# A change to a kernel

A Trainium2 kernel in Tile for eight cores. Each change is traced through the code before it is run; then its result is given, and at the end why.

## The inputs

From the reference program:

~~~python
kernel_name = 'mk_vit_tower_d1_tok_img768_r4_e442e7'
~~~

The reference program's inputs, by name, type and shape, before any split over the cores:

~~~text
x: bfloat16 [64, 3, 224, 224]
L0_tok_W: bfloat16 [192, 768]
L0_tok_b: bfloat16 [192]
L0_attn_qkv_w: bfloat16 [576, 192]
L0_attn_qkv_b: bfloat16 [576]
L0_attn_ln_g: bfloat16 [192]
L0_attn_ln_b: bfloat16 [192]
L0_ffn_W1: bfloat16 [8, 768, 192]
L0_ffn_b1: bfloat16 [8, 768]
L0_ffn_W2: bfloat16 [8, 192, 768]
L0_ffn_b2: bfloat16 [8, 192]
L0_ffn_Wr1: bfloat16 [192, 192]
L0_ffn_br1: bfloat16 [192]
L0_ffn_Wr2: bfloat16 [8, 192]
L0_ffn_br2: bfloat16 [8]
~~~

## The kernel

This version passes the check below.

~~~python
import contextlib
import itertools
import concourse.bass as bass
from concourse import mybir
from concourse.masks import make_identity
from concourse.replica_groups import get_cc_xor_peer_info
BF = mybir.dt.bfloat16
F32 = mybir.dt.float32
I32 = mybir.dt.int32
U32 = mybir.dt.uint32
ACTF = mybir.ActivationFunctionType
ALU = mybir.AluOpType
AX = mybir.AxisListType
CORES = ("core_a", "core_b", "hbm")
RG = [list(range(8))]
NB = 8
NT = 196
H2 = 98
D = 192
NE = 8
CAP = NB * NT
UNIT = 256
NU = 20
ROW = 196
NA = 4
NF = 14
EPS = 1e-5
BIG = float(1 << 20)
def input_shard_spec():
    return {
        "x": (CORES, None, None, None),
        "L0_ffn_W1": (CORES, None, None),
        "L0_ffn_b1": (CORES, None),
        "L0_ffn_W2": (CORES, None, None),
    }
def kernel(tc, ins, outs):
    nc = tc.nc
    V, S, G, T = nc.vector, nc.scalar, nc.gpsimd, nc.tensor
    out = outs[0]
    st, st0 = contextlib.ExitStack(), contextlib.ExitStack()
    with tc.sbuf_pool(name="const", bufs=1) as cp, st0, st:
        up = st0.enter_context(tc.sbuf_pool(name="unit", bufs=4))
        ps2 = st.enter_context(tc.psum_pool(name="ps2", bufs=2))
        ps1 = st.enter_context(tc.psum_pool(name="ps1", bufs=3))
        psa = st.enter_context(tc.psum_pool(name="psa", bufs=1))
        ap = st.enter_context(tc.sbuf_pool(name="attn", bufs=1))
        wp = st.enter_context(tc.sbuf_pool(name="work", bufs=2))
        def P2(dt=F32):
            return ps2.tile([128, 2, 512 if dt == F32 else 1024], dt, name="p2" + ("f" if dt == F32 else "b"), tag="p2")
        def P1(dt=F32):
            return ps1.tile([128, 512 if dt == F32 else 1024], dt, name="p1" + ("f" if dt == F32 else "b"), tag="p1")
        flip = [0]
        def evac(dst, src):
            flip[0] ^= 1
            if flip[0]:
                S.copy(dst, src)
            else:
                V.tensor_copy(dst, src)
        xv = ins["x"].rearrange("b c (hp ph) w -> (b c hp) (ph w)", ph=16)
        xt = [wp.tile([84, 16 * 224], BF, name=f"x{i}", tag="x", bufs=3) for i in range(4)]
        def bc(ap1d, p, n):
            return ap1d.rearrange("(o n) -> o n", o=1).broadcast_to([p, n])
        def row(nm):
            return ins[nm].rearrange("(o n) -> o n", o=1)
        S.preload_act_table_set("natural_log_exp_and_others")
        wt_raw = ap.tile([96, 2, 768], BF, name="wt_raw", tag="s2")
        nc.scalar.dma_start(wt_raw[:], ins["L0_tok_W"].rearrange("(a p) f -> p a f", p=96))
        for hh in range(2):
            nc.sync.dma_start(xt[0][:, hh * 1792:(hh + 1) * 1792], xv[0:84, hh * 1792:(hh + 1) * 1792])
        qkv_raw = ap.tile([96, 6, 192], BF, name="qkv_raw", tag="s3")
        nc.scalar.dma_start(qkv_raw[:], ins["L0_attn_qkv_w"].rearrange("(a p) f -> p a f", p=96))
        tokb = ap.tile([H2, 192], BF, name="tokb")
        nc.sync.dma_start(tokb[:], bc(ins["L0_tok_b"], H2, 192))
        rows = cp.tile([8, 256], BF, name="rows")
        V.memset(rows[:], 0.0)
        qbr = cp.tile([3, 2, 64], BF, name="qbr")
        nc.sync.dma_start(qbr[:], ins["L0_attn_qkv_b"][0:384].rearrange("(s m f) -> m s f", s=2, m=3))
        nc.sync.dma_start(rows[0:1, 0:192], row("L0_attn_ln_g"))
        nc.sync.dma_start(rows[1:2, 0:192], row("L0_attn_ln_b"))
        nc.sync.dma_start(xt[1][:], xv[84:168, :])
        nc.sync.dma_start(rows[2:3, 0:192], row("L0_ffn_br1"))
        bvb = cp.tile([H2, 192], BF, name="bvb")
        nc.sync.dma_start(bvb[:], bc(ins["L0_attn_qkv_b"][384:576], H2, 192))
        w1_raw = ap.tile([128, 6, 192], BF, name="w1_raw")
        nc.sync.dma_start(w1_raw[:], ins["L0_ffn_W1"].rearrange("e (a p) d -> p (e a) d", p=128))
        nc.sync.dma_start(xt[2][:], xv[168:252, :])
        w2_raw = ap.tile([96, 2, 768], BF, name="w2_raw", tag="s2")
        nc.sync.dma_start(w2_raw[:], ins["L0_ffn_W2"].rearrange("e (a p) f -> p (e a) f", p=96))
        wr1_raw = ap.tile([96, 2, 192], BF, name="wr1_raw")
        nc.sync.dma_start(wr1_raw[:], ins["L0_ffn_Wr1"].rearrange("(a p) d -> p a d", p=96))
        wr2_raw = ap.tile([8, 192], BF, name="wr2_raw")
        nc.sync.dma_start(wr2_raw[:], ins["L0_ffn_Wr2"][:, :])
        br2b = cp.tile([H2, 8], BF, name="br2b")
        nc.sync.dma_start(br2b[:], bc(ins["L0_ffn_br2"], H2, 8))
        nc.sync.dma_start(xt[3][:], xv[252:336, :])
        ident = cp.tile([128, 128], BF, name="ident")
        make_identity(nc, ident[:])
        epsb = {}
        for nm, val in (("a", EPS * EPS), ("b", EPS)):
            t = cp.tile([128, 1], F32, name="eps" + nm)
            V.memset(t[:], val)
            epsb[nm] = t
        onesf = cp.tile([128, 128], BF, name="onesf")
        V.memset(onesf[:], 1.0)
        run = cp.tile([128, 8], F32, name="run")
        V.memset(run[:], 0.0)
        PTW = 2 * 392 + 32
        pts = []
        for i in range(4):
            t = cp.tile([H2, PTW], BF, name=f"pt{i}")
            V.memset(t[:, 784:PTW], 0.0)
            pts.append(t)
        tts, vas, bufn = [], [], [0]
        for i in range(3):
            t = cp.tile([128, 2, 2, 198], BF, name=f"tt{i}")
            V.memset(t[:, :, :, 0:198:197], 0.0)
            tts.append(t)
            t = cp.tile([H2, 2, 2, 12, 17], BF, name=f"va{i}")
            V.memset(t[:, :, :, :, 16:17], 1.0)
            vas.append(t)
        wqk = cp.tile([128, 3, 2, 384], BF, name="wqk")
        V.memset(wqk[:], 0.0)
        wvv = cp.tile([128, 2, 192], BF, name="wvv")
        V.memset(wvv[:], 0.0)
        h0 = cp.tile([H2, 16, 192], F32, name="h0")
        h = cp.tile([H2, 16, 192], F32, name="h")
        recs = cp.tile([H2, 8, 24], F32, name="recs")
        yb = cp.tile([H2, 16, 2, ROW], BF, name="yb")
        xs = nc.dram_tensor("xs_rows", [NE * CAP + UNIT, ROW], BF)
        yt = nc.dram_tensor("yt_rows", [2 * CAP, D], BF)
        w1a = cp.tile([97, 8, 1536], BF, name="w1a")
        w2a = cp.tile([128, 8, 1152], BF, name="w2a")
        b2z = cp.tile([128, 8, 192], BF, name="b2z")
        ones1 = cp.tile([128, 128], BF, name="ones1")
        ltri = cp.tile([H2, H2], BF, name="ltri")
        iota8 = cp.tile([H2, 8], F32, name="iota8")
        iotau = cp.tile([128, NU], F32, name="iotau")
        iotas = cp.tile([128, 2], F32, name="iotas")
        iotak = cp.tile([128, 8], F32, name="iotak")
        ebase = cp.tile([128, 8], F32, name="ebase")
        xus = [cp.tile([97, 2, UNIT], BF, name=f"xu{i}") for i in range(4)]
        def late_constants():
            G.iota(iota8[:], [[1, 8]], base=0, channel_multiplier=0, allow_small_or_imprecise_dtypes=True)
            G.iota(ebase[:], [[CAP, 8]], base=0, channel_multiplier=0, allow_small_or_imprecise_dtypes=True)
            G.affine_select(out=ltri[:], in_=onesf[0:H2, 0:H2], pattern=[[1, H2]], compare_op=ALU.is_gt, fill=0.0,
                            base=0, channel_multiplier=-1)
            G.iota(yb[:].bitcast(I32)[:, :, :, 96:97].rearrange("p a b o -> p a (b o)"), [[2 * H2, 16], [1, 2]], base=0, channel_multiplier=2)
            G.memset(yb[:, :, :, 195:196], 0.0)
            zt = cp.tile([128, 4 * ROW], BF, name="zt")
            V.memset(zt[:], 0.0)
            xz = xs[:, :].rearrange("(q p a b) f -> q p a (b f)", q=5, p=128, b=4)
            for q in range(5):
                nc.sync.dma_start(xz[q], zt[:].unsqueeze(1).broadcast_to([128, 5, 4 * ROW]))
            yield
            G.iota(iotau[:], [[1, NU]], base=0, channel_multiplier=0, allow_small_or_imprecise_dtypes=True)
            G.iota(iotas[:], [[128, 2]], base=0, channel_multiplier=1, allow_small_or_imprecise_dtypes=True)
            G.iota(iotak[:], [[UNIT, 8]], base=0, channel_multiplier=0, allow_small_or_imprecise_dtypes=True)
            V.memset(b2z[:], 0.0)
            nc.sync.dma_start(b2z[0:1, :, :], ins["L0_ffn_b2"].rearrange("(o e) d -> o e d", o=1))
            G.memset(ones1[:], 0.0)
            G.memset(ones1[0:1, :], 1.0)
            for t in xus:
                G.memset(t[96:97, :, :], 1.0)
            yield
        SYNC = mybir.DependencyInfo(mybir.DependencyClass.Sync, mybir.DependencyReason.DATA)
        scat, early = {}, []
        def scatter(key, **kw):
            i = G.indirect_dma_start(in_offset=None, **kw)
            for j in scat.setdefault(key, []):
                tc.declare_no_dep(i.ins, j.ins, reason="disjoint rows")
            if key == "xs":
                for j in early:
                    tc.declare_no_dep(i.ins, j.ins, reason="rows of earlier pairs")
            scat[key].append(i)
        def after_scatters(key, inst):
            for j in scat[key]:
                tc.add_manual_dep(inst.ins, j.ins.name, SYNC, reason="rows of every scatter")
        tokw = ap.tile([128, 3, 2, 192], BF, name="tokw")
        wt_re = ap.tile([96, 2, 3, 2, 128], BF, name="wt_re", tag="s1")
        for a in range(2):
            for t3 in range(3):
                src = wt_raw[:, a, t3 * 256:(t3 + 1) * 256].rearrange("p (pw q) -> p q pw", pw=16)
                dst = wt_re[:, a, t3].rearrange("p hf (ph pw) -> p (hf ph) pw", pw=16)
                (S.copy if a else V.tensor_copy)(dst, src)
        for t3 in range(3):
            p = P1(BF)
            for hf in range(2):
                for a in range(2):
                    T.transpose(p[:, (hf * 2 + a) * 96:(hf * 2 + a + 1) * 96], wt_re[:, a, t3, hf, :], ident[0:96, 0:96])
            evac(tokw[:, t3].rearrange("p a b -> p (a b)"), p[:, 0:384])
        cols = cp.tile([128, 2, 8], F32, name="cols")
        brc = cp.tile([96, 2, 8], F32, name="brc")
        qkb = cp.tile([128, 2, 2, 3], F32, name="qkb")
        def prepare_qkv():
            V.tensor_copy(rows[:, 192:256], rows[:, 128:192])
            p = P1(BF)
            for c in range(2):
                T.transpose(p[:, c * 8:c * 8 + 8], rows[:, c * 128:(c + 1) * 128], ident[0:8, 0:8])
                T.transpose(p[0:96, 16 + c * 8:24 + c * 8], rows[:, c * 96:(c + 1) * 96], ident[0:8, 0:8])
            V.tensor_copy(cols[:].rearrange("p a b -> p (a b)"), p[:, 0:16])
            V.tensor_copy(brc[:].rearrange("p a b -> p (a b)"), p[0:96, 16:32])
            dup = wp.tile([96, 6, 128], BF, name="dup", bufs=1)
            V.tensor_copy(dup[:].rearrange("p a (r j) -> p a r j", r=2),
                          qkv_raw[:, :, 128:192].unsqueeze(2).broadcast_to([96, 6, 2, 64]))
            for blk in range(6):
                p = P1(BF)
                T.transpose(p[:, 0:96], qkv_raw[:, blk, 0:128], ident[0:96, 0:96])
                T.transpose(p[:, 96:192], dup[:, blk, :], ident[0:96, 0:96])
                if blk < 4:
                    s, hb = blk // 2, (blk % 2) * 6
                    dst = wqk[:, :, s, :].rearrange("p k (h r j) -> p k h r j", h=12, r=2)[:, :, hb:hb + 6]
                    src = p[:, 0:192].rearrange("p (c h j) -> p c h j", c=2, h=6)
                    sa, sb = (0.3, -0.05) if s == 0 else (1.0, 1.0)
                    S.mul(dst[:, 0, :, 0, :], src[:, 0], sa)
                    V.tensor_scalar_mul(dst[:, 2, :, 1, :], src[:, 0], sb)
                    S.mul(dst[0:64, 1, :, 0, :], src[0:64, 1], sa)
                    V.tensor_scalar_mul(dst[64:128, 1, :, 1, :], src[64:128, 1], sb)
                else:
                    V.tensor_copy(wvv[:, 0, (blk - 4) * 96:(blk - 3) * 96], p[:, 0:96])
                    V.tensor_copy(wvv[0:64, 1, (blk - 4) * 96:(blk - 3) * 96], p[0:64, 96:192])
            for s in range(2):
                t = cp.tile([3, 2, 4, 2, 16], BF, name=f"qbs{s}")
                src = qbr[:, s, :].rearrange("m (h j) -> m h j", h=4)
                sa, sb = (0.3, -0.05) if s == 0 else (1.0, 1.0)
                V.tensor_scalar_mul(t[:, 0, :, 0, :], src, sa)
                V.tensor_scalar_mul(t[:, 0, :, 1, :], src, 3.0 * sb)
                V.memset(t[:, 1, :, 0, :], 0.0)
                V.tensor_scalar_mul(t[:, 1, :, 1, :], src, -sb)
                p = P1(BF)
                for r in range(2):
                    T.transpose(p[:, r * 4:r * 4 + 3], t[:, r].rearrange("p a b c -> p (a b c)"), ident[0:3, 0:3])
                V.tensor_copy(qkb[:, s], p[:, 0:8].rearrange("p (a b) -> p a b", a=2)[:, :, 0:3])
        def prepare_late():
            pass
        wr1 = cp.tile([96, 2, 192], BF, name="wr1")
        wr2 = cp.tile([96, 2, 8], BF, name="wr2")
        def experts():
            w1m = ap.tile([97, 2, 768], BF, name="w1m", tag="s1")
            w2m = ap.tile([128, 6, 192], BF, name="w2m", tag="s3")
            V.memset(w1m[96:97, 1, :], 0.0)
            nc.sync.dma_start(w1m[96:97, 0, :], ins["L0_ffn_b1"][:, :])
            for dc in range(2):
                p = P1(BF)
                for a in range(6):
                    T.transpose(p[0:96, a * 128:(a + 1) * 128], w1_raw[:, a, dc * 96:(dc + 1) * 96], ident[:])
                S.copy(w1m[0:96, dc], p[0:96, 0:768])
                yield
            for q in range(2):
                p = P1(BF)
                for f in range(3):
                    for a in range(2):
                        fc = q * 3 + f
                        T.transpose(p[:, f * 192 + a * 96:f * 192 + (a + 1) * 96], w2_raw[:, a, fc * 128:(fc + 1) * 128], ident[0:96, 0:96])
                V.tensor_copy(w2m[:, q * 3:(q + 1) * 3].rearrange("p f d -> p (f d)"), p[:, 0:576])
                yield
            p = P1(BF)
            for dc in range(2):
                for a in range(2):
                    T.transpose(p[0:96, (dc * 2 + a) * 96:(dc * 2 + a + 1) * 96], wr1_raw[:, a, dc * 96:(dc + 1) * 96], ident[0:96, 0:96])
            V.tensor_copy(wr1[:].rearrange("p a b -> p (a b)"), p[0:96, 0:384])
            p = P1(BF)
            for dc in range(2):
                T.transpose(p[0:96, dc * 8:dc * 8 + 8], wr2_raw[:, dc * 96:(dc + 1) * 96], ident[0:8, 0:8])
            V.tensor_copy(wr2[:].rearrange("p a b -> p (a b)"), p[0:96, 0:16])
            yield
            gather["ctx"] = tc.collective(replica_groups=RG, shared_outs=[w1a[:], w2a[:]], sems=1)
            cc = gather["cc"] = gather["ctx"].__enter__()
            gather["n"] = cc.remote_dma_broadcast_einops(w1a[:], w1m[:].rearrange("p a b -> p (a b)"), remote_sem=cc.sems[0], repeat="R p f -> S p R f")
            gather["n"] += cc.remote_dma_broadcast_einops(w2a[:], w2m[:].rearrange("p a b -> p (a b)"), remote_sem=cc.sems[0], repeat="R p f -> S p R f")
            yield
        def experts_wait():
            cc = gather["cc"]
            cc.wait_inc(cc.sems[0], gather["n"], acquire=[w1a[:], w2a[:]])
            gather["ctx"].__exit__(None, None, None)
            yield
        gather = {}
        def rstd_of(mv, n, scale, bias, nm):
            r = wp.tile([H2, n], F32, name="rs" + nm)
            S.activation(r[:], mv[:, :, 1], ACTF.Ln, bias=epsb[nm][0:H2, :], scale=scale)
            S.activation(r[:], r[:], ACTF.Exp, scale=-0.5)
            return r
        ptn = [0]
        def stage_tok(pr):
            xT = wp.tile([128, 2, 2, 588], BF, name="xT", bufs=1)
            xr = wp.tile([84, 14, 2, 128], BF, name="xr", bufs=1)
            for hf in range(2):
                sx = xt[pr][:, hf * 1792:(hf + 1) * 1792].rearrange("p (ph wp pw) -> p wp ph pw", ph=8, wp=14)
                dx = xr[:, :, hf, :].rearrange("p wp (ph pw) -> p wp ph pw", pw=16)
                for b in range(2):
                    (G if pr else V).tensor_copy(dx[:, 7 * b:7 * b + 7], sx[:, 7 * b:7 * b + 7])
            yield
            for hf in range(2):
                dst = xT[:, hf].rearrange("p i (r b w) -> p b (i r) w", b=2, w=7)
                for b in range(2):
                    p = P1(BF)
                    for w in range(7):
                        T.transpose(p[:, w * 84:(w + 1) * 84], xr[:, b * 7 + w, hf, :], ident[0:84, 0:84])
                    (V.tensor_copy if b and hf else S.copy)(dst[:, b], p[:, 0:588].rearrange("p (w r) -> p r w", w=7))
                    yield
            for im in range(2):
                p = P1()
                pv = p[0:H2, 0:384].rearrange("p (c e) -> p c e", c=2)
                for c in range(2):
                    for k in range(6):
                        hf, t3 = k // 3, k % 3
                        lhsT = xT[:, hf, im, :].rearrange("p (n c t) -> p c t n", t=3, c=2)[:, c, t3, :]
                        T.matmul(pv[:, c], lhsT=lhsT, rhs=tokw[:, t3, hf, :], start=(k == 0), stop=(k == 5))
                    if c == 0:
                        yield
                ci = (2 * pr + im) * 2
                V.tensor_add(h0[:, ci:ci + 2, :], pv, tokb[:].unsqueeze(1).broadcast_to([H2, 2, 192]))
                yield
        def ln_stats(x, ci, n):
            st = wp.tile([H2, n, 6], F32, name="st")
            mv = wp.tile([H2, n, 2], F32, name="mv")
            for c in range(n):
                V.bn_stats(st[:, c, :], x[:, ci + c, :])
                V.bn_aggr(mv[:, c, :], st[:, c, :])
            return mv
        def stage_qkv(pr, res, i0=0, ni=2):
            ci, n = pr * 4 + 2 * i0, 2 * ni
            mv = ln_stats(h0, ci, n)
            rs = rstd_of(mv, n, 1.0 + EPS, EPS * EPS, "a")
            yield
            z = wp.tile([H2, n, 256], BF, name="z", bufs=1)
            nb = wp.tile([H2, n], F32, name="nb")
            V.tensor_scalar_mul(nb[:], mv[:, :, 0], -1.0)
            V.tensor_tensor(nb[:], nb[:], rs[:], ALU.mult)
            for c in range(n):
                S.activation(z[:, c, 0:192], h0[:, ci + c, :], ACTF.Identity, bias=nb[:, c:c + 1], scale=rs[:, c:c + 1])
                V.tensor_copy(z[:, c, 192:256], z[:, c, 128:192])
            slot = bufn[0] % 3
            bufn[0] += 1
            tt = tts[slot][:, :, 0:ni]
            yield
            p = P1(BF)
            pv = p[:, 0:392 * ni].rearrange("p (k i c n) -> p k i c n", k=2, i=ni, c=2)
            for c in range(n):
                for k in range(2):
                    T.transpose(pv[:, k, c // 2, c % 2, :], z[:, c, k * 128:(k + 1) * 128], ident[0:H2, 0:H2])
            tv = tt[:, :, :, 1:197].rearrange("p k i (n c) -> p k i c n", c=2)
            S.activation(tv[:, 0], pv[:, 0], ACTF.Identity, bias=cols[:, 0, 1:2], scale=cols[:, 0, 0:1])
            V.tensor_scalar(tv[:, 1], pv[:, 1], cols[:, 1, 0:1], cols[:, 1, 1:2], ALU.mult, ALU.add)
            yield
            va = vas[slot]
            for im in range(ni):
                p = P1()
                pv = p[0:H2, 0:384].rearrange("p (c e) -> p c e", c=2)
                for c in range(2):
                    for k in range(2):
                        T.matmul(pv[:, c], lhsT=tt[:, k, im, 1 + c:197:2] if c == 0 else tt[:, k, im, 2:198:2], rhs=wvv[:, k, :], start=(k == 0), stop=(k == 1))
                V.tensor_tensor(va[:, im, :, :, 0:16], pv.rearrange("p c (h j) -> p c h j", h=12),
                                bvb[:].rearrange("p (h j) -> p h j", h=12).unsqueeze(1).broadcast_to([H2, 2, 12, 16]), ALU.add)
                yield
            sh = wp.tile([128, 2, ni, 196], BF, name="sh", bufs=1)
            bx = wp.tile([128, ni, 196], BF, name="bx")
            V.tensor_tensor(sh[:], tt[:, :, :, 0:196], tt[:, :, :, 2:198], ALU.add)
            V.tensor_tensor(tt[64:128, 1, :, 1:197], sh[64:128, 1], tt[64:128, 1, :, 1:197], ALU.add)
            V.tensor_tensor(bx[:], sh[:, 0], tt[:, 0, :, 1:197], ALU.add)
            yield
            qk = wp.tile([128, 2, 3, ni, 196], BF, name="qk")
            for m in range(3):
                for s in range(2):
                    p = P1()
                    mv3 = (tt[:, 0, :, 1:197], tt[:, 1, :, 1:197], bx[:])
                    for k in range(3):
                        T.matmul(p[:, 0:196 * ni].rearrange("p (i n) -> p i n", i=ni), lhsT=wqk[:, k, s, m * 128:(m + 1) * 128], rhs=mv3[k], start=(k == 0), stop=(k == 2))
                    dv = qk[:, s, m].rearrange("p i (c n) -> p i c n", c=2)
                    sv = p[:, 0:196 * ni].rearrange("p (i n c) -> p i c n", i=ni, c=2)
                    if s == 0:
                        S.activation(dv, sv, ACTF.Identity, bias=qkb[:, s, 0, m:m + 1])
                    else:
                        V.tensor_scalar_add(dv, sv, qkb[:, s, 0, m:m + 1])
                    if s == 0:
                        yield
                e = qk[:, :, m, :, 0:196:195]
                V.tensor_tensor(e, e, qkb[:, :, 1, m:m + 1].unsqueeze(3).broadcast_to([128, 2, ni, 2]), ALU.add)
                yield
            for i in range(ni):
                res[(pr, i0 + i)] = (qk[:, 0, :, i, :], qk[:, 1, :, i, :], va[:, i])
        def stage_attn(pr, res, ims=(0, 1), exact=False):
            for im in ims:
                qt, kt, va = res[(pr, im)]
                av = psa.tile([128, 512], F32, name="av")
                avv = av[:, 0:408].rearrange("p (n h j) -> p n h j", n=2, h=12)
                prev = None
                def values(g, pt):
                    for hh in range(2):
                        hd = g * 2 + hh
                        for n in range(2):
                            for mc in range(2):
                                o = hh * 392 + mc * 196 + n * H2
                                T.matmul(avv[:, n, hd, :], lhsT=pt[:, o:o + 128], rhs=va[:, mc, hd, :], start=(mc == 0), stop=(mc == 1))
                for g in range(6):
                    m, r0 = g // 2, (g % 2) * 64
                    pt = pts[ptn[0] % 4]
                    ptn[0] += 1
                    sp = P2()
                    for hh in range(2):
                        r = r0 + hh * 32
                        a, b = (qt, kt) if exact else (kt, qt)
                        for mc in range(2):
                            T.matmul(sp[0:H2, hh, mc * 196:(mc + 1) * 196], lhsT=a[r:r + 32, m, mc * H2:(mc + 1) * H2],
                                     rhs=b[r:r + 32, m, :], start=True, stop=True, tile_position=(r, 0))
                    if not exact:
                        S.activation(pt[:, 0:784].rearrange("p (h n) -> p h n", h=2), sp[0:H2, :, 0:392], ACTF.Exp)
                    else:
                        sv = sp[0:H2, :, 0:392].rearrange("p h (n m) -> p h n m", n=2)
                        nm = wp.tile([H2, 2, 2], F32, name="nm")
                        V.tensor_reduce(nm[:], sv, AX.X, ALU.max)
                        V.tensor_scalar_mul(nm[:], nm[:], -1.0)
                        pn = wp.tile([H2, 2, 2, 196], BF, name="pn", bufs=1)
                        for hh in range(2):
                            for n in range(2):
                                S.activation(pn[:, hh, n], sv[:, hh, n], ACTF.Exp, bias=nm[:, hh, n:n + 1])
                        pp = P1(BF)
                        for hh in range(2):
                            for mc in range(2):
                                for n in range(2):
                                    o = hh * 392 + mc * 196 + n * H2
                                    T.transpose(pp[0:H2, o:o + H2], pn[:, hh, n, mc * H2:(mc + 1) * H2], ident[0:H2, 0:H2])
                        V.tensor_copy(pt[:, 0:784], pp[0:H2, 0:784])
                    if prev:
                        values(*prev)
                    prev = (g, pt)
                    yield
                values(*prev)
                rec = recs[:, 2 * pr + im].rearrange("p (n h) -> p n h", n=2)
                V.reciprocal(rec, avv[0:H2, :, :, 16])
                o = wp.tile([H2, 2, 12, 16], F32, name="o")
                V.tensor_tensor(o[:], avv[0:H2, :, :, 0:16], rec.unsqueeze(3).broadcast_to([H2, 2, 12, 16]), ALU.mult)
                ci = (2 * pr + im) * 2
                V.tensor_tensor(h[:, ci:ci + 2, :], h0[:, ci:ci + 2, :], o[:].rearrange("p n h j -> p n (h j)"), ALU.add)
                yield
        def stage_route(ci, n, res):
            mv = ln_stats(h, ci, n)
            rs = rstd_of(mv, n, 1.0, EPS, "b")
            yield
            nb = wp.tile([H2, n], F32, name="nb")
            V.tensor_scalar_mul(nb[:], mv[:, :, 0], -1.0)
            V.tensor_tensor(nb[:], nb[:], rs[:], ALU.mult)
            for c in range(n):
                hv = h[:, ci + c, :].unsqueeze(1).broadcast_to([H2, 2, 192])
                if c % 2:
                    S.activation(yb[:, ci + c, :, 0:192], hv, ACTF.Identity, bias=nb[:, c:c + 1], scale=rs[:, c:c + 1])
                else:
                    V.tensor_scalar(yb[:, ci + c, :, 0:192], hv, mv[:, c, 0:1], rs[:, c:c + 1], ALU.subtract, ALU.mult)
            yield
            p = P1(BF)
            pv = p[0:96, 0:196 * n].rearrange("p (k n) -> p k n", k=2)
            for c in range(n):
                for k in range(2):
                    T.transpose(pv[:, k, c * H2:(c + 1) * H2], yb[:, ci + c, 0, k * 96:(k + 1) * 96], ident[0:H2, 0:H2])
            yT = wp.tile([96, 2, H2 * n], BF, name="yT")
            S.copy(yT[:, 0], pv[:, 0])
            V.tensor_copy(yT[:, 1], pv[:, 1])
            yield
            rT = wp.tile([96, 2, H2 * n], BF, name="rT")
            for m in range(2):
                p = P1()
                for k in range(2):
                    T.matmul(p[0:96, 0:H2 * n], lhsT=wr1[:, k, m * 96:(m + 1) * 96], rhs=yT[:, k, :], start=(k == 0), stop=(k == 1))
                if m == 0:
                    S.activation(rT[:, m], p[0:96, 0:H2 * n], ACTF.Relu, bias=brc[:, m, 2:3])
                else:
                    V.tensor_scalar(rT[:, m], p[0:96, 0:H2 * n], brc[:, m, 2:3], 0.0, ALU.add, ALU.max)
                yield
            p = P1()
            pv = p[0:H2, 0:8 * n].rearrange("p (c e) -> p c e", c=n)
            for c in range(n):
                for k in range(2):
                    T.matmul(pv[:, c], lhsT=rT[:, k, c * H2:(c + 1) * H2], rhs=wr2[:, k, :], start=(k == 0), stop=(k == 1))
            sc = wp.tile([H2, n, 8], F32, name="sc")
            V.tensor_tensor(sc[:], pv, br2b[:].unsqueeze(1).broadcast_to([H2, n, 8]), ALU.add)
            mx = wp.tile([H2, n, 8], F32, name="mx")
            ix = wp.tile([H2, n, 8], U32, name="ix")
            for c in range(n):
                V.max(mx[:, c, :], sc[:, c, :])
                V.max_index(ix[:, c, :], mx[:, c, :], sc[:, c, :])
            ixf = wp.tile([H2, 2, n], F32, name="ixf")
            V.tensor_copy(ixf[:], ix[:, :, 0:2].rearrange("p c k -> p k c"))
            oh = wp.tile([H2, 2 * n, 8], F32, name="oh")
            V.tensor_tensor(oh[:], iota8[:].unsqueeze(1).broadcast_to([H2, 2 * n, 8]),
                            ixf[:].rearrange("p k c -> p (k c)").unsqueeze(2).broadcast_to([H2, 2 * n, 8]), ALU.is_equal)
            mk = wp.tile([H2, n, 8], BF, name="mk")
            V.tensor_tensor(mk[:], oh[:, 0:n, :], oh[:, n:2 * n, :], ALU.add)
            yield
            pr_ = P1()
            rk = pr_[0:H2, 0:8 * n]
            T.matmul(rk, lhsT=ltri[:], rhs=mk[:].rearrange("p c e -> p (c e)"), start=True, stop=False)
            for j in range(1, n):
                T.matmul(pr_[0:H2, 8 * j:8 * n], lhsT=onesf[0:H2, 0:H2], rhs=mk[:, 0:n - j, :].rearrange("p c e -> p (c e)"),
                         start=False, stop=(j == n - 1))
            tot = P1()
            for c in range(n):
                T.matmul(tot[:, 0:8], lhsT=onesf[0:H2, :], rhs=mk[:, c, :], start=(c == 0), stop=(c == n - 1))
            yield
            base = wp.tile([H2, 8], F32, name="base")
            V.tensor_tensor(base[:], run[0:H2, :], ebase[0:H2, :], ALU.add)
            pos = wp.tile([H2, n, 8], F32, name="pos")
            V.tensor_tensor(pos[:], rk.rearrange("p (c e) -> p c e", c=n), base[:].unsqueeze(1).broadcast_to([H2, n, 8]), ALU.add)
            V.tensor_tensor(run[:], run[:], tot[:, 0:8], ALU.add)
            for k in range(2):
                V.tensor_tensor(oh[:, n * k:n * k + n, :], oh[:, n * k:n * k + n, :], pos[:], ALU.mult)
            pf = wp.tile([H2, 2 * n], F32, name="pf")
            V.tensor_reduce(pf[:], oh[:], AX.X, ALU.add)
            pi = wp.tile([H2, 2 * n], U32, name="pi", bufs=4)
            V.tensor_copy(pi[:], pf[:])
            d = wp.tile([H2, n], F32, name="d")
            V.tensor_tensor(d[:], mx[:, :, 1], mx[:, :, 0], ALU.subtract)
            S.activation(d[:], d[:], ACTF.Exp)
            w = wp.tile([H2, 2, n], F32, name="w")
            V.tensor_scalar_add(w[:, 0], d[:], 1.0)
            V.reciprocal(w[:, 0], w[:, 0])
            V.tensor_tensor(w[:, 1], w[:, 0], d[:], ALU.mult)
            V.tensor_copy(yb[:, ci:ci + n, :, 194], w[:].rearrange("p k c -> p c k"))
            res[ci] = pi
            yield
        def stage_scatter(ci, n, res, key="xs"):
            pi = res[ci]
            for c in range(n):
                for k in range(2):
                    scatter(key, out=xs[:, :], out_offset=bass.IndirectOffsetOnAxis(ap=pi[:, k * n + c:k * n + c + 1], axis=0),
                                         in_=yb[:, ci + c, k, :], bounds_check=NE * CAP - 1, oob_is_err=False)
                yield
        inv, meta = [], []
        for i, n in enumerate((NA, NU)):
            inv.append(cp.tile([128, n, 2], I32, name=f"inv{i}"))
            meta.append(cp.tile([1, 2, n], I32, name=f"meta{i}"))
        nui = cp.tile([1, 1], I32, name="nui")
        taken = cp.tile([128, 8], F32, name="taken")
        V.memset(taken[:], 0.0)
        def plan_units(w):
            N = (NA, NU)[w]
            def tmp(nm, *shape):
                return wp.tile(list(shape), F32, name=nm, bufs=1)
            cmp_, ue, uc, ucx = tmp("cmp", 128, 8, 7), tmp("ue", 128, 8), tmp("uc", 128, 8), tmp("ucx", 128, 8)
            left, first, gr, gl = tmp("left", 128, 8), tmp("first", 128, 8), tmp("gr", 128, 8), tmp("gl", 128, 8)
            lim = iotak[:, 1 - w:8 - w].unsqueeze(1).broadcast_to([128, 8, 7])
            if w == 0:
                left, first = run, ebase
            else:
                V.scalar_tensor_tensor(left[:], in0=taken[:], scalar=-float(UNIT), in1=run[:], op0=ALU.mult, op1=ALU.add)
            V.tensor_tensor(cmp_[:], left[:].unsqueeze(2).broadcast_to([128, 8, 7]), lim, ALU.is_gt if w else ALU.is_ge)
            V.tensor_reduce(ue[:], cmp_[:], AX.X, ALU.add)
            V.tensor_tensor_scan(uc[:], onesf[:, 0:8], ue[:], 0.0, ALU.mult, ALU.add)
            V.tensor_tensor(ucx[:], uc[:], ue[:], ALU.subtract)
            if w == 0:
                V.tensor_scalar_min(uc[:], uc[:], float(NA))
                V.tensor_scalar_min(ucx[:], ucx[:], float(NA))
                V.tensor_tensor(taken[:], uc[:], ucx[:], ALU.subtract)
            else:
                V.scalar_tensor_tensor(first[:], in0=taken[:], scalar=float(UNIT), in1=ebase[:], op0=ALU.mult, op1=ALU.add)
            iu = iotau[:, 0:N].unsqueeze(2).broadcast_to([128, N, 8])
            def by_unit(t):
                return t[:].unsqueeze(1).broadcast_to([128, N, 8])
            c1, c2, c3 = (tmp(nm, 128, NU, 8)[:, 0:N] for nm in ("c1", "c2", "c3"))
            et, ct, ft = (tmp(nm, 128, NU)[:, 0:N] for nm in ("et", "ct", "ft"))
            V.tensor_tensor(c1, by_unit(uc), iu, ALU.is_le)
            V.tensor_tensor(c3, by_unit(ucx), iu, ALU.is_le)
            V.scalar_tensor_tensor(gr[:], in0=ucx[:], scalar=-float(UNIT), in1=first[:], op0=ALU.mult, op1=ALU.add)
            V.tensor_tensor(c3, c3, c1, ALU.subtract)
            V.tensor_tensor(c2[0:1], c3[0:1], by_unit(gr)[0:1], ALU.mult)
            V.tensor_reduce(ft[0:1], c2[0:1], AX.X, ALU.add)
            V.scalar_tensor_tensor(meta[w][:, 1, :], in0=iotau[0:1, 0:N], scalar=float(UNIT), in1=ft[0:1], op0=ALU.mult, op1=ALU.add)
            V.tensor_reduce(et, c1, AX.X, ALU.add)
            V.scalar_tensor_tensor(gl[:], in0=ucx[:], scalar=float(UNIT), in1=left[:], op0=ALU.mult, op1=ALU.add)
            V.tensor_scalar_min(meta[w][:, 0, :], et[0:1], 7.0)
            V.tensor_tensor(c2, c3, by_unit(gl), ALU.mult)
            V.tensor_reduce(ct, c2, AX.X, ALU.add)
            V.scalar_tensor_tensor(ct, in0=iotau[:, 0:N], scalar=-float(UNIT), in1=ct, op0=ALU.mult, op1=ALU.add)
            invf = tmp("invf", 128, NU, 2)[:, 0:N]
            V.tensor_tensor(invf, iotas[:].unsqueeze(1).broadcast_to([128, N, 2]), ct.unsqueeze(2).broadcast_to([128, N, 2]), ALU.is_ge)
            V.tensor_scalar_mul(inv[w][:], invf, BIG)
            if w:
                V.tensor_copy(nui[:], uc[0:1, 7:8])
        w1v = w1a[:].rearrange("p e (k f) -> p e k f", k=2)
        w2v = w2a[:].rearrange("p e (f d) -> p e f d", f=6)
        def stage_units(w, a, b, pool, bank, key="yt", xkeys=("xs",)):
            us, di, gf, md, ex = {}, {}, {}, {}, {}
            def unit_load(u):
                r = nc.sync.value_load(meta[w][0:1, 1, u:u + 1], min_val=0, max_val=NE * CAP)
                us[u] = up.tile([128, 2, ROW], BF, name="us", bufs=6)
                ld = nc.sync.dma_start(us[u][:], xs[bass.ds(r, UNIT), :].rearrange("(s p) f -> p s f", p=128))
                for k in xkeys:
                    after_scatters(k, ld)
                if w == 0:
                    early.append(ld)
            def unit_in(u):
                p = bank("pt", BF)
                pv = p[0:96, 0:2 * UNIT].rearrange("p (k n) -> p k n", k=2)
                for s in range(2):
                    for k in range(2):
                        T.transpose(pv[:, k, s * 128:(s + 1) * 128], us[u][:, s, k * 96:(k + 1) * 96], ident[:])
                V.tensor_copy(xus[u % 4][0:96], pv)
                di[u] = up.tile([128, 2], U32, name="di", bufs=4)
                V.tensor_tensor(di[u][:], us[u][:].bitcast(I32)[:, :, 96:97].rearrange("p s o -> p (s o)"), inv[w][:, u, :], ALU.max)
                gf[u] = up.tile([128, 2], F32, name="gf", bufs=4)
                V.tensor_copy(gf[u][:], us[u][:, :, 194])
            def unit_mid(u):
                e = ex[u] = T.value_load(meta[w][0:1, 0, u:u + 1], min_val=0, max_val=7)
                xu = xus[u % 4]
                md[u] = pool.tile([128, 6, UNIT], BF, name="md", tag="x", bufs=3)
                for q in range(3):
                    p = bank("pm", F32)
                    p = p[:, 0:2 * UNIT].rearrange("p (f n) -> p f n", f=2)
                    for f in range(2):
                        fc = q * 2 + f
                        for k in range(2):
                            kk = 97 if k == 0 else 96
                            T.matmul(p[:, f], lhsT=w1v[0:kk, bass.ds(e, 1), k, fc * 128:(fc + 1) * 128].rearrange("p a b -> p (a b)"),
                                     rhs=xu[0:kk, k, :], start=(k == 0), stop=(k == 1))
                    if q != 1:
                        S.activation(md[u][:, 2 * q:2 * q + 2], p, ACTF.Relu)
                    else:
                        V.tensor_scalar_max(md[u][:, 2 * q:2 * q + 2], p, 0.0)
                    yield
            def unit_out(u):
                e = ex[u]
                p = bank("py", F32)
                pv = p[:, 0:384].rearrange("p (s d) -> p s d", s=2)
                yw = pool.tile([128, 2, 192], BF, name="yw", bufs=3)
                for s in range(2):
                    for fc in range(6):
                        T.matmul(pv[:, s], lhsT=md[u][:, fc, s * 128:(s + 1) * 128], rhs=w2v[:, bass.ds(e, 1), fc, :].rearrange("p a b -> p (a b)"),
                                 start=(fc == 0), stop=False)
                    T.matmul(pv[:, s], lhsT=ones1[:], rhs=b2z[:, bass.ds(e, 1), :].rearrange("p a b -> p (a b)"), start=False, stop=True)
                    if s == 0:
                        yield
                S.mul(yw[:, 0], pv[:, 0], gf[u][:, 0:1])
                V.tensor_scalar_mul(yw[:, 1], pv[:, 1], gf[u][:, 1:2])
                for s in range(2):
                    scatter(key, out=yt[:, :], out_offset=bass.IndirectOffsetOnAxis(ap=di[u][:, s:s + 1], axis=0),
                            in_=yw[:, s, :], bounds_check=2 * CAP - 1, oob_is_err=False)
                yield
            ahead = 5
            if w == 0:
                ahead = NA + 5
                for t in range(a, b):
                    unit_load(t)
                yield
            for t in range(a - 5, b):
                if a <= t + ahead < b:
                    unit_load(t + ahead)
                if a <= t + 2 < b:
                    unit_in(t + 2)
                    yield
                if a <= t + 1 < b:
                    yield from unit_mid(t + 1)
                if a <= t < b:
                    yield from unit_out(t)
        half = []
        def attn_bank(nm, dt):
            if nm != "pm":
                return P1(dt)
            if not half:
                p = P2()
                half.append(p[:, 1])
                return p[:, 0]
            return half.pop()
        chain = itertools.chain
        def drain(g):
            for _ in g:
                pass
        def turns(*gens):
            gens = list(gens)
            while gens:
                for g in list(gens):
                    if next(g, 1) == 1:
                        gens.remove(g)
                    else:
                        yield
        def weave(fg, *streams):
            due = [0.0] * len(streams)
            for _ in fg:
                for i, (g, rate) in enumerate(streams):
                    due[i] += rate
                    while due[i] >= 1:
                        due[i] -= 1
                        next(g, 1)
        def check_sums():
            rv = recs[:].rearrange("p a b -> p (a b)")
            ext = wp.tile([H2, 2], F32, name="ext")
            V.tensor_reduce(ext[:, 0:1], rv, AX.X, ALU.max)
            V.tensor_reduce(ext[:, 1:2], rv, AX.X, ALU.min)
            bad = wp.tile([H2, 2], BF, name="bad")
            V.tensor_scalar(bad[:, 0:1], ext[:, 0:1], 1e12, None, ALU.is_gt)
            V.tensor_scalar(bad[:, 1:2], ext[:, 1:2], 1e-30, None, ALU.is_lt)
            p = P1()
            T.matmul(p[0:1, 0:2], lhsT=onesf[0:H2, 0:1], rhs=bad[:], start=True, stop=True)
            V.tensor_reduce(badn[:], p[0:1, 0:2], AX.X, ALU.add)
            V.tensor_copy(badi[:], badn[:])
        badn = cp.tile([1, 1], F32, name="badn")
        badi = cp.tile([1, 1], I32, name="badi")
        speci = cp.tile([1, 1], I32, name="speci")
        def planning(w):
            plan_units(w)
            yield
        def routed(ci, n, key="xs"):
            return chain(stage_route(ci, n, rt), stage_scatter(ci, n, rt, key))
        def urgent(g):
            while True:
                with tc.high_priority():
                    if next(g, 1) == 1:
                        return
                yield
        res, rt = {}, {}
        tok0 = stage_tok(0)
        for _ in range(7):
            next(tok0)
        prepare_qkv()
        drain(tok0)
        drain(urgent(stage_qkv(0, res, 0, 1)))
        prepare_late()
        for pr in range(4):
            if pr == 0:
                bg = turns(stage_qkv(0, res, 1, 1), stage_tok(1))
                weave(stage_attn(0, res, (0,)), (bg, 20 / 7))
                drain(bg)
                bg = turns(stage_qkv(1, res), chain(experts(), late_constants()), stage_tok(2))
                weave(stage_attn(0, res, (1,)), (bg, 28 / 7))
            elif pr == 1:
                bg = turns(stage_qkv(2, res), routed(0, 4), stage_tok(3))
                weave(stage_attn(1, res), (bg, 33 / 14))
            elif pr == 2:
                bg = turns(urgent(routed(4, 4)), stage_qkv(3, res))
                weave(stage_attn(2, res, (0,)), (bg, 20 / 7))
                bg = chain(bg, urgent(chain(routed(8, 2), planning(0))))
                weave(stage_attn(2, res, (1,)), (bg, 2))
            else:
                ffn = stage_units(0, 0, NA, wp, attn_bank, "ya")
                next(ffn)
                bg = chain(urgent(routed(10, 2)), experts_wait())
                weave(stage_attn(3, res, (0,)), (bg, 16 / 7))
                drain(bg)
                bg = urgent(routed(12, 2))
                weave(stage_attn(3, res, (1,)), (bg, 12 / 7), (ffn, 0.3))
            if pr < 3:
                drain(bg)
        weave(bg, (ffn, 1))
        weave(urgent(chain(routed(14, 2), planning(1))), (ffn, 1))
        check_sums()
        drain(ffn)
        V.tensor_scalar(speci[:], nui[:], float(NF), None, ALU.is_gt)
        V.tensor_tensor(speci[:], speci[:], badi[:], ALU.add)
        st.close()
        wp = st.enter_context(tc.sbuf_pool(name="work2", bufs=2, reuse_waits="tile"))
        pst = st.enter_context(tc.psum_pool(name="pst", bufs=2, reuse_waits="tile"))
        psm = st.enter_context(tc.psum_pool(name="psm", bufs=4, reuse_waits="tile"))
        psy = st.enter_context(tc.psum_pool(name="psy", bufs=2, reuse_waits="tile"))
        pools = {"pt": pst, "pm": psm, "py": psy}
        def ffn_bank(nm, dt):
            return pools[nm].tile([128, 512 if dt == F32 else 1024], dt, name=nm)
        drain(stage_units(1, 0, NF, wp, ffn_bank))
        special = nc.values_load(speci[0:1, 0:1], min_val=0, max_val=256)
        st.close()
        with tc.If(special > 0, preferred_fallthrough_block=False):
            ps2 = st.enter_context(tc.psum_pool(name="ps2x", bufs=2))
            ps1 = st.enter_context(tc.psum_pool(name="ps1x", bufs=3))
            psa = st.enter_context(tc.psum_pool(name="psax", bufs=1))
            wp = st.enter_context(tc.sbuf_pool(name="workx", bufs=2))
            unsafe = nc.values_load(badi[0:1, 0:1], min_val=0, max_val=256)
            with tc.If(unsafe > 0, preferred_fallthrough_block=False):
                V.memset(run[:], 0.0)
                V.memset(taken[:], 0.0)
                for pr in range(4):
                    drain(stage_qkv(pr, res))
                    drain(stage_attn(pr, res, exact=True))
                    drain(routed(4 * pr, 4, "xf"))
                plan_units(1)
                drain(stage_units(1, 0, NF, wp, attn_bank, "yf", ("xf",)))
            drain(stage_units(1, NF, NF + 2, wp, attn_bank, "yg", ("xs", "xf")))
            used = nc.values_load(nui[0:1, 0:1], min_val=0, max_val=NU)
            with tc.If(used > NF + 2, preferred_fallthrough_block=False):
                drain(stage_units(1, NF + 2, NU, wp, attn_bank, "yh", ("xs", "xf")))
            st.close()
        wp = st.enter_context(tc.sbuf_pool(name="work3", bufs=2, reuse_waits="tile"))
        psy = st.enter_context(tc.psum_pool(name="psy3", bufs=4, reuse_waits="tile"))
        ytv = yt[:, :].rearrange("(c p k) d -> p c k d", p=H2, k=2)
        NP = 8
        fin = [wp.tile([H2, 2, 192], BF, name=f"fin{q}", bufs=1) for q in range(NP)]
        every = [wp.tile([H2, 8, 2 * 192], BF, name=f"every{q}", bufs=1) for q in range(NP)]
        ov = out.rearrange("(r q) (p c) d -> q p r (c d)", r=8, q=NP, c=2)
        with tc.collective(replica_groups=RG, shared_outs=[e[:] for e in every], sems=8) as cc:
            for j in range(4):
                yy = wp.tile([H2, 4, 2, 192], BF, name="yy", bufs=4)
                ld = (nc.scalar if j % 2 else nc.sync).dma_start(yy[:], ytv[:, 4 * j:4 * j + 4])
                for k in ("ya", "yt", "yf", "yg", "yh"):
                    after_scatters(k, ld)
                for b in range(2):
                    q = 2 * j + b
                    p = psy.tile([128, 512], F32, name="py")
                    pv = p[0:H2, 0:384].rearrange("p (c d) -> p c d", c=2)
                    for k in range(2):
                        T.matmul(pv, lhsT=ident[0:H2, 0:H2], rhs=yy[:, 2 * b:2 * b + 2, k, :], start=(k == 0), stop=(k == 1))
                    V.tensor_tensor(fin[q][:], pv, h[:, 2 * q:2 * q + 2, :], ALU.add)
            for arm in tc.SwitchCoreId([mybir.EngineType.Pool, mybir.EngineType.SP, mybir.EngineType.Activation]):
                rank = arm.logical % 8
                if rank:
                    peer = get_cc_xor_peer_info(arm.logical, rank, node_id_4=arm.node_id_4)
                    for q in range(NP):
                        cc.remote_dma(every[q][:, rank, :], fin[q][:].rearrange("p a b -> p (a b)"), remote_sem=cc.sems[q // 2 * 2 + rank % 2],
                                      pid=peer.peer_pid, routing_id=peer.peer_routing_id, dma_engine_mask=peer.peer_dma_mask)
                else:
                    incs = [2 * sum(bin(get_cc_xor_peer_info(arm.logical, r, node_id_4=arm.node_id_4).peer_dma_mask).count("1") for r in range(1, 8) if r % 2 == odd)
                            for odd in range(2)]
                    cc.wait_entry_barrier(synchronizes=[e[:] for e in every])
                    own = iter(range(NP))
                    for j, odd, mine in ((0, 0, 4), (1, 0, 2), (2, 0, 2), (0, 1, 0), (3, 0, 0), (1, 1, 0), (2, 1, 0), (3, 1, 0)):
                        for q in itertools.islice(own, mine):
                            (nc.scalar if q % 2 else nc.sync).dma_start(ov[q, :, 0], fin[q][:].rearrange("p a b -> p (a b)"))
                        cc.wait_inc(cc.sems[2 * j + odd], incs[odd], acquire=[every[2 * j][:, 2 - odd:8:2], every[2 * j + 1][:, 2 - odd:8:2]])
                        for q in (2 * j, 2 * j + 1):
                            (nc.scalar if q % 2 else nc.sync).dma_start(ov[q, :, 2 - odd:8:2], every[q][:, 2 - odd:8:2])
~~~

## The check

Each version is built for the chip and then run in the instruction-level simulator with its race detector on. The run must end, and the outputs must be finite and agree with the reference within bounds. A version can fail by a data race, a semaphore race, a deadlock, NaN or inf, wrong values, a read of memory that it has not written, or a refusal by the build. The simulator fills memory that was never written with NaN and refuses most reads of bytes that still belong to an earlier tile. Tile gives a tile its slot at its first write; tiles of one tag take their slots in the order in which the code first writes them, while other ready work may be reordered; a deadlock over slots is found when the kernel is built. The race detector takes semaphore waits and drains, with what follows from them, as order. Queue order serves between TensorE's matmuls and transposes, except in the row-tile case below; on another engine it does not order a compute instruction's write after an earlier compute instruction's read, whatever the distance. It also counts as data races, when nothing orders them, two engines on one PSUM bank and 32-partition quadrant, reads included; two matmuls from different row tiles of one tiling mode into one bank and quadrant; and two Pool instructions in which different Q7 cores both read or both write the same 16 partitions, the cores being counted from each operand's start partition. A wait on an engine's compute instruction covers its earlier compute instructions. Most reads of SBUF or PSUM bytes last written under another tensor's name are refused, padding included.

## Change 1, to the kernel above

~~~diff
--- before.py
+++ after.py
@@ -22,7 +22,7 @@
 UNIT = 256
 NU = 20
 ROW = 196
-NA = 4
+NA = 3
 NF = 14
 EPS = 1e-5
 BIG = float(1 << 20)
~~~

### Trace

1. The diff has one hunk: `NA = 4` becomes `NA = 3`. It alters the shapes of `inv0` and `meta0` (now [128,3,2] and [1,2,3]), `N` and both clamps in `plan_units(0)`, `ahead = NA + 5`, and the range of `stage_units(0, 0, NA, wp, attn_bank, "ya")`. Through that range it alters the number of `attn_bank("pm", ...)` calls on tag `p2` of `ps2`.

2. Do shapes and indices still agree in `plan_units(0)`? `c1`, `c2`, `c3`, `et`, `ct`, `ft` and `invf` are cut to `[:, 0:N]` with N = 3, and `meta[w][:, 1, :]` is [1,3]. Units 0, 1 and 2 index `meta[0]` and `inv[0]`. Every index stays inside.

3. Are all rows still handled once? `taken` is the difference of the sums clamped at 3. Plan 1 uses `left = run - 256*taken` and `first = ebase + 256*taken`. A fourth full unit that was early before moves into plan 1, which is sized NU = 20. The upper bound on all units is 3136/256 plus at most one partial unit per expert, under 21, so at most 20. Values remain consistent. `nui` may rise by one, and `speci` compares it with 14; that only makes the fallback somewhat more likely, with no wrong value from it.

4. Does the early pipeline still load everything? The first `next(ffn)` loads units 0, 1, 2. Then `ahead` = 8 and t runs -5 to 2, so t + 8 runs from 3 and `a <= t + ahead < b` never holds: no double load. `unit_in(0)` comes at t = -2. At t = -1 come `unit_in(1)` and mid 0; at t = 0 `unit_in(2)`, mid 1 and out 0; at t = 1 mid 2 and out 1; at t = 2 out 2. Each unit goes in, mid, out. `us` has 6 slots for 3 tiles, which suffices.

5. Could a held half block attention's `P2` tiles? In the last attention weave `ffn` advances at 0.3 over 7 steps, about two yields: these reach `unit_in(0)` and `unit_in(1)`. No `pm` bank is asked for until attention has taken its last `P2`. That place closes.

6. Does `attn_bank` end balanced? `if not half:` makes a tile by `P2()`, stores `p[:, 1]` and returns `p[:, 0]`; the next call pops. `unit_mid` asks three times per unit. With four units there were 12 calls: six tiles, `half` empty. With three units there are 9:
   - unit 0: tile A0, A1, B0;
   - unit 1: B1, C0, C1;
   - unit 2: D0, D1, E0.
   After the ninth call `half` holds E1, the second bank of the fifth tile, unused.

7. Who takes E1? `drain(ffn)` ends, then `st.close()` closes `ps2`, `ps1` and `psa`. The main second pass uses `ffn_bank`, which never touches `half`. The list is never cleared. The fallback `stage_units(1, 0, NF, wp, attn_bank, "yf", ("xf",))` is traced at build whatever the runtime value of `unsafe`. Its first `pm` call finds `half` non-empty and pops E1. The following matmuls write E1 and an activation reads it, so tile E gains accessors inside the conditional block.

8. What follows for slots? PSUM has 8 banks: `ps2` 2 x 2, `ps1` 3 and `psa` 1 fill them. `pst` 2, `psm` 4 and `psy` 2 also fill all 8, so some of them must take the banks of E. A tile is released after all its accessors; E's last accessors are now inside the `If`. The second pass, whose tiles need E's two banks, precedes that block, and the branch condition `special` and the block follow it. The new tiles would need E's release, and E's release needs code behind them: a cycle. Whether the builder objects earlier to a tile of a closed pool is not shown.

9. Do later users repair the parity? `yf` asks 42 times, the next call 6, the last 12: all even, so a leftover half is carried across each `If` boundary as well. The passing version was balanced at each of these points.

10. Weighing: arithmetic, shapes and the early pipeline hold. The stale half-tile is certain, since tracing the conditional code always pops it. It is met at build time, before any value or race can show. The likeliest form is a slot cycle on PSUM found at build; a plain refusal over a tile of a closed pool is the runner-up, and a pass would require a lenient builder with the branch not taken.

Verdict before the run: it deadlocks (chance of passing: 9 in 100).

### Result

The version deadlocked.

~~~text
concourse.bass_interp.DeadlockException: Deadlock detected!
Tile us_2871 (needed by I-2872, InstDMACopy from kernel.py::584) is waiting for a slot of tag 'us' (without tag= or offset=, a tile's tag is its name) of pool 'unit' (bufs=6); all of that tag's slots are held by us_2695, us_2706, us_2717, us_2728, us_2749, us_2798.
Tile di_2952 (needed by I-2953, InstTensorTensor from kernel.py::597) is waiting for a slot of tag 'di' (without tag= or offset=, a tile's tag is its name) of pool 'unit' (bufs=4); all of that tag's slots are held by di_2736, di_2757, di_2806, di_2879.
Tile gf_2954 (needed by I-2955, InstTensorCopy from kernel.py::599) is waiting for a slot of tag 'gf' (without tag= or offset=, a tile's tag is its name) of pool 'unit' (bufs=4); all of that tag's slots are held by gf_2738, gf_2759, gf_2808, gf_2881.
If the tiles on a line above must be live at the same time, raise bufs= for their tag or give some of them another tag.
Core 0, ins I-2673, BassTilePoolBoundary (release boundary of pool ps2) from kernel.py::746 deadlocked waiting for instruction I-6238, InstMatmult from kernel.py::611 to complete in instruction I-2673
Core 0, ins I-2673, BassTilePoolBoundary (release boundary of pool ps2) from kernel.py::746 deadlocked waiting for instruction I-6239, InstMatmult from kernel.py::611 to complete in instruction I-2673
Core 0, ins I-2673, BassTilePoolBoundary (release boundary of pool ps2) from kernel.py::746 deadlocked waiting for instruction I-6242, InstActivation from kernel.py::614 to complete in instruction I-2673
Core 0, ins I-2673, BassTilePoolBoundary (release boundary of pool ps2) from kernel.py::746 deadlocked waiting for instruction I-13832, BassTileRelease from test.py::544 to start in instruction I-2673
Core 0, ins I-2677, BassTilePoolBoundary (alloc boundary of pool pst) from kernel.py::748 deadlocked waiting for instruction I-2673, BassTilePoolBoundary (release boundary of pool ps2) from kernel.py::746 to start in instruction I-2677
[cut]
~~~

## Trying a fix

Steps 6 to 8 found it: the half left by nine `pm` calls. I-2673, the release boundary of `ps2`, waits for matmuls I-6238, I-6239 and activation I-6242, likely the fallback's; I-2677 for `pst` waits for I-2673. The message is cut. The repair must empty `half` before `st.close()`.

~~~diff
--- before.py
+++ after.py
@@ -742,4 +742,5 @@
         check_sums()
         drain(ffn)
+        half.clear()
         V.tensor_scalar(speci[:], nui[:], float(NF), None, ALU.is_gt)
         V.tensor_tensor(speci[:], speci[:], badi[:], ALU.add)
~~~

With `half` empty, the fallback's first `pm` call makes a fresh tile from `ps2x`, so the closed pool gains no later accessor. The fallback's 42, 6 and 12 calls are even and leave nothing over. The fifth early tile has its own matmuls and activation, so it is released normally. What remains is that `nui` may rise above 14 and run the fallback, or that a hidden ordering fault shows; both seem unlikely. Chance of passing: 90 in 100.

The patched version passed the check.

The run confirms that emptying `half` closes the fault and that the check finds no second one behind it; the patched version was not run on a chip. The patch cures: the closed pool's tile gains no accessor in the `If`, no order is added, and NA = 3 stays. It gives up only a bank of the fifth early tile, which no early call uses. The later counts 42, 6 and 12 are even, so no other place needs mending. The message names no caller, but lines 611 and 614 are the matmul and the ReLU activation of `unit_mid`. The early pass is traced before `st.close()` and the main second pass takes `ffn_bank`, so these later accessors of `ps2` can only come from the fallback, by way of `half`.

## Why change 1 failed

The rule comes from the code and the message: the release boundary of a pool waits for every accessor of its tiles, and code traced inside an `If` counts, whether or not the branch is taken. Banks that a later pool needs before that `If` then cannot come free where the `If` in turn depends on that pool's work: a cycle. Before the change, the even number of "pm" calls, 12 for four units, left nothing in `half` when `ps2` was closed.

The trace in hindsight. Step 7, with the parity count of step 6, decided it; steps 6 and 7 hold as counted, and step 8 names the cycle. Its open doubt, whether the builder objects earlier to a tile of a closed pool, is settled: the report is a deadlock between pool boundaries, so the runner-up of step 10 did not occur. The failing version never reached the plan values and the early pipeline of steps 2 to 4. The patched version keeps NA = 3 and passes, which bears them out for the inputs of the check.

To carry over. When a changed trip count feeds a helper that keeps state between calls, such as a parked half tile, count its calls and check that, when the pool is closed, nothing remains that a later call would take; code traced under a runtime `If` still counts as an accessor.
